# A change to a kernel

A Trainium2 kernel in raw Bass. Each change is traced through the code before it is run; then its result is given, and at the end why.

## The inputs

From the reference program:

~~~python
kernel_name = 'mk_gnn_preln_d2_gnn_r8_844b83'
~~~

The reference program's inputs, by name, type and shape:

~~~text
x: float32 [6250, 512]
src: int32 [100000]
dst: int32 [100000]
edge_attr_8: float32 [100000, 8]
L0_gnn_W: float32 [512, 512]
L0_gnn_b: float32 [512]
L0_gnn_w_att_src: float32 [8, 64]
L0_gnn_w_att_dst: float32 [8, 64]
L1_gnn_W_self: float32 [512, 512]
L1_gnn_W_neigh: float32 [512, 512]
L1_gnn_bias: float32 [512]
L1_gnn_gamma: float32 [512]
L1_gnn_beta: float32 [512]
~~~

## The kernel

This version passes the check below. Parts that the changes do not touch are left out, as marked.

~~~python
import concourse.bass as bass
from concourse import mybir
from contextlib import ExitStack
F32 = mybir.dt.float32
F32R = mybir.dt.float32r
BF16 = mybir.dt.bfloat16
I32 = mybir.dt.int32
ALU = mybir.AluOpType
ACT = mybir.ActivationFunctionType
AX = mybir.AxisListType
N_NODES, N_EDGES, DIM, HEADS = 6250, 100000, 512, 8
HEAD_DIM = DIM // HEADS
P = 128
KC = DIM // P
NT = -(-N_NODES // P)
LAST_ROWS = N_NODES - (NT - 1) * P
CHUNKS = P // HEADS
TILES = -(-N_EDGES // (P * CHUNKS)) * CHUNKS
TPC = TILES // CHUNKS
CHUNK = TPC * P
PAIRS = TILES // 2
LAST_PAIR = (N_EDGES - 1) // (2 * P)
ROWS = TILES // 8
ROW_EDGES = 8 * P
FULL_ROWS = N_EDGES // ROW_EDGES
REST = N_EDGES - FULL_ROWS * ROW_EDGES
FULL_TILES = N_EDGES // P
BUCKETS = NT + 1
PAD_DST = 8000
BIG = 1e38
EPS = 1e-5
SLOPE = 0.2
RING = 8
WEIGHED, WORK = 5, 3
AHEAD = 2
GW = 2 * DIM
EW = HEADS + 1
COUNT_STEPS, PLACE_STEPS = 8, 17
CODE = 512
def wait(eng, sem, value):
    if not (isinstance(value, int) and value <= 0):
        eng.wait_ge(sem, value)
def ring(buf, u, depth, width):
    return buf[:, bass.ds((u % depth) * width, width)]
def gnn_kernel(nc, x, src, dst, dist, w0t, b0, att_src, att_dst, wst, wnt, bias, gamma, beta, out):
    h_tab = nc.dram_tensor("h_tab", (NT * P, DIM), F32).ap()
    es_tab = nc.dram_tensor("es_tab", (NT * P, HEADS), F32).ap()
    x1_tab = nc.dram_tensor("x1_tab", (NT * P, DIM), F32).ap()
    h1_tab = nc.dram_tensor("h1_tab", (NT * P, DIM), F32).ap()
    dst_tab = nc.dram_tensor("dst_tab", (TILES * P, 1), I32).ap()
    src_tab = nc.dram_tensor("src_tab", (TILES * P, 1), I32).ap()
    dist_tab = nc.dram_tensor("dist_tab", (TILES * P, HEADS), F32).ap()
    ctx = ExitStack()
    with ctx:
        def sb(name, shape, dt=F32):
            return ctx.enter_context(nc.sbuf_tensor(name, shape, dt))
        def sem(name):
            return ctx.enter_context(nc.semaphore(name))
# ... lines 59 to 78 left out
        idx_ring = sb("idx_ring", [P, RING * 2], I32)
        xt = [sb(f"xt{k}", [P, DIM]) for k in range(2)]
        hn = [sb(f"hn{k}", [P, DIM]) for k in range(2)]
        hT = [sb(f"hT{k}", [P, DIM]) for k in range(2)]
# ... lines 83 to 110 left out
        ends = sb("ends", [P, 4])
        rows = sb("rows", [1, 4 * P])
        cont = sb("cont", [1, P])
        one = sb("one", [1, P])
# ... lines 115 to 120 left out
        with nc.sbuf_tensor("edf", [P, 2 * CHUNK], F32) as edf:
            pass
        with nc.sbuf_tensor("msg", [P, WEIGHED * GW], F32) as msg:
# ... lines 124 to 129 left out
        ps = [ctx.enter_context(nc.psum_tensor(f"bank{b}", [P, 512], F32)) for b in range(8)]
# ... lines 131 to 154 left out
        b_mm = sem("b_mm"); b_cnt = sem("b_cnt"); b_tr = sem("b_tr"); b_row = sem("b_row"); b_code = sem("b_code")
        x_in = [sem(f"x_in{k}") for k in range(2)]
        h_out = [sem(f"h_out{k}") for k in range(2)]
        es_out = [sem(f"es_out{k}") for k in range(2)]
        a_st = sem("a_st"); a_mv = sem("a_mv"); a_sd = sem("a_sd"); a_rs = sem("a_rs"); a_nm = sem("a_nm")
        a_h0 = sem("a_h0"); a_tr = sem("a_tr"); a_hT = sem("a_hT"); a_mm = sem("a_mm"); a_hb = sem("a_hb")
        a_h = sem("a_h"); a_ms = sem("a_ms"); a_md = sem("a_md"); a_es = sem("a_es"); a_ed = sem("a_ed")
        d_split = sem("d_split")
# ... lines 163 to 196 left out
        def part_of_coef(first, n):
            return coef[:, first:first + n]
# ... lines 199 to 206 left out
        zeros_m = part_of_coef(13 * P, P)
        dst_f, n_above, lo_f, base_f, rank_f, place_f = (part_of_coef(14 * P + q, 1) for q in range(6))
        dst_col, src_col, place_i = (part_of_coef(15 * P + q, 1).bitcast(I32) for q in range(3))
        dist_col = part_of_coef(16 * P, HEADS)
        block = ctx.enter_context(nc.Block())
        def disorder(eng):
            eng.wait_ge(o_flag, 1)
            c = eng.value_load(flag[0:1, 0:1], min_val=0, max_val=N_EDGES)
            return eng.snap(c)
        def sort_tiles(eng, body):
            body(0, P)
            with eng.Fori(1, FULL_TILES) as t:
                body(t, P)
            body(FULL_TILES, N_EDGES - FULL_TILES * P)
        def bounds(eng, d):
            c = eng.value_load(code[0:1, bass.ds(d, 1)], min_val=0, max_val=LAST_PAIR * CODE + LAST_PAIR)
            lo = nc.s_assert_within(c // CODE, 0, LAST_PAIR, skip_runtime_bounds_check_because="a count of pairs")
            hi = nc.s_assert_within(c % CODE, 0, LAST_PAIR, skip_runtime_bounds_check_because="a count of pairs")
            return eng.snap(lo), eng.snap(hi)
        def rest_of(eng, lo, hi, body):
            with eng.If(lo < hi):
                with eng.Fori(lo + 1, hi + 1) as u:
                    body(u)
                eng.nop()
            eng.nop()
        def second_then_rest(eng, lo, hi, second, between, body, after=None, end=None, last=None):
            second_pair = nc.s_assert_within(lo + 1, 1, LAST_PAIR, skip_runtime_bounds_check_because="lo < hi")
            def if_second(step):
                with eng.If(lo < hi):
                    step()
                    eng.nop()
                eng.nop()
            if_second(lambda: second(second_pair))
            between()
            if after:
                if_second(lambda: after(second_pair))
            with eng.If(lo + 1 < hi):
                with eng.Fori(lo + 2, hi + 1) as u:
                    body(u)
                eng.nop()
            eng.nop()
            if end:
                end()
            if last:
                if_second(lambda: last(hi))
        def node_tiles(eng, body, peeled=2):
            for d in range(peeled):
                body(d, d % 2)
            with eng.Fori(peeled // 2, NT // 2 - 1) as j:
                body(2 * j, 0)
                body(2 * j + 1, 1)
            for d in range(NT - 3, NT):
                body(d, d % 2)
        def tiles_by_two(eng, body):
            body(0, 0, 0)
            body(1, 1, 0)
            with eng.Fori(1, NT // 2) as j:
                body(2 * j, 0, j)
                body(2 * j + 1, 1, j)
            body(NT - 1, 0, NT // 2)
        def from_tile(d, first):
            return not isinstance(d, int) or d >= first
        def in_tiles(d):
            return not isinstance(d, int) or 0 <= d < NT
        def tile_done(eng, d, lo, done_f, done_b):
            eng.wait_ge(done_f, d)
            eng.wait_ge(done_b, lo + WORK)
        def slot_free(eng, firsts, u, done_f, done_b):
            wait(eng, done_f, firsts)
            wait(eng, done_b, u)
        def load_row(eng, row, of, signal):
            eng.dma_start(row[:, :], of.rearrange("(a n) -> a n", a=1).to_broadcast([P, DIM])).then_inc(signal, 16)
        @block.sync
        def _(sp):
            def edge_rows(part, of, width, signal, skip=0):
                n, rest = FULL_ROWS * ROW_EDGES * width, REST * width - skip
                sp.dma_start(part[0:FULL_ROWS, :],
                             of[skip:n + skip].rearrange("(r e) -> r e", r=FULL_ROWS)).then_inc(signal, 16)
                sp.dma_start(part[FULL_ROWS:FULL_ROWS + 1, 0:rest],
                             of[n + skip:n + skip + rest].rearrange("(r e) -> r e", r=1)).then_inc(signal, 16)
            sp.dma_start(xt[0][:, :], x[0:P, :]).then_inc(x_in[0], 16)
            sp.wait_ge(padded, 5)
            edge_rows(dst_c, dst, 1, o_in)
            edge_rows(dst_next, dst, 1, o_in, skip=1)
            sp.dma_start(xt[1][:, :], x[P:2 * P, :]).then_inc(x_in[1], 16)
            def edge_loads(dst, src, dist):
                edge_rows(src_c, src, 1, s_ec)
                edge_rows(dist_c, dist.rearrange("e h -> (e h)"), HEADS, s_dist)
                for c in range(CHUNKS):
                    n = min(CHUNK, N_EDGES - c * CHUNK)
                    sp.dma_start(dst_s[c * HEADS:(c + 1) * HEADS, 0:n],
                                 dst[c * CHUNK:c * CHUNK + n].rearrange("(a n) -> a n", a=1)
                                 .to_broadcast([HEADS, n])).then_inc(s_ds, 16)
            def column(of, t, n):
                return of[bass.ds(t * P, n)].rearrange("(p a) -> p a", a=1)
            def feed_count(t, n):
                sp.wait_ge(c_v[0], COUNT_STEPS * t + 1)
                sp.dma_start(dst_col[0:n, :], column(dst, t, n)).then_inc(c_in[0], 16)
            def feed_place(t, n):
                for q in range(3):
                    wait(sp, c_o[q], 16 * t)
                sp.wait_ge(c_v[1], PLACE_STEPS * t + 1)
                sp.dma_start(dst_col[0:n, :], column(dst, t, n)).then_inc(c_in[1], 16)
                sp.dma_start(src_col[0:n, :], column(src, t, n)).then_inc(c_src, 16)
                sp.dma_start(dist_col[0:n, :], dist[bass.ds(t * P, n), :]).then_inc(c_dist, 16)
            fallen = disorder(sp)
            with sp.If(fallen > 0):
                sp.wait_ge(c_pad, 1)
                sort_tiles(sp, feed_count)
                sp.wait_ge(c_start, 1)
                sort_tiles(sp, feed_place)
                for q in range(3):
                    sp.wait_ge(c_o[q], 16 * (FULL_TILES + 1))
                dst_sorted = dst_tab.rearrange("e a -> (e a)")
                edge_rows(dst_c, dst_sorted, 1, s_ec)
                edge_loads(dst_sorted, src_tab.rearrange("e a -> (e a)"), dist_tab)
            with sp.If(fallen < 1):
                sp.sem_inc(s_ec, 32)
                edge_loads(dst, src, dist)
            sp.nop()
            def store(i, k):
                sp.wait_ge(a_h, i + 1)
                sp.dma_start(h_tab[bass.ds(i * P, P), :], ho[k][:, :]).then_inc(h_out[k], 16)
                sp.wait_ge(a_es, i + 1)
                sp.dma_start(es_tab[bass.ds(i * P, P), :], es_st[k][:, :]).then_inc(es_out[k], 16)
            def load(i, k, n=P):
                sp.wait_ge(a_h0, i - 1)
                sp.dma_start(xt[k][0:n, :], x[bass.ds(i * P, n), :]).then_inc(x_in[k], 16)
            with sp.Fori(0, NT // 2 - 1) as j:
                load(2 * j + 2, 0)
                store(2 * j, 0)
                load(2 * j + 3, 1)
                store(2 * j + 1, 1)
            load(NT - 1, 0, LAST_ROWS)
            store(NT - 3, 0)
            store(NT - 2, 1)
            store(NT - 1, 0)
            sp.wait_ge(e_sg, 1)
            def hand(j, k):
                sp.dma_start(st_i[k][:, :], src_g[:, bass.ds(j * CHUNKS, CHUNKS)]).then_inc(st_in[k], 16)
            def move(j, k, n):
                sp.wait_ge(eg_in[k], 16 * CHUNKS * (n + 1))
                sp.dma_start(es_all[:, bass.ds(j * P, P)], es_r[k][:, :]).then_inc(es_mv[k], 16)
            hand(0, 0)
            hand(1, 1)
            sp.wait_ge(e_ev, 20)
            with sp.Fori(0, TPC // 2 - 1) as j:
                move(2 * j, 0, j)
                hand(2 * j + 2, 0)
                move(2 * j + 1, 1, j)
                hand(2 * j + 3, 1)
            move(TPC - 3, 0, TPC // 2 - 1)
            hand(TPC - 1, 0)
            move(TPC - 2, 1, TPC // 2 - 1)
            move(TPC - 1, 0, TPC // 2)
            with sp.Fori(0, PAIRS // RING) as i:
                for k in range(RING):
                    sp.wait_ge(g_in[k], 32 * (i + 1))
                    sp.sem_inc(in0, 1)
            sp.sem_inc(in0, AHEAD - 1)
            sp.dma_start(ws.rearrange("p (k n) -> p k n", k=KC),
                         wst.rearrange("(k p) n -> p k n", p=P)).then_inc(s_w1, 16)
            sp.dma_start(wn.rearrange("p (k n) -> p k n", k=KC),
                         wnt.rearrange("(k p) n -> p k n", p=P)).then_inc(s_w1, 16)
            for row, of in ((row_bias, bias), (row_gamma, gamma), (row_beta, beta)):
                load_row(sp, row, of, s_w1)
            with sp.Fori(0, PAIRS // RING) as i:
                for k in range(RING):
                    sp.wait_ge(g_in[k], 32 * (i + 1) + 32 * (PAIRS // RING))
                    sp.sem_inc(in1, 1)
        @block.gpsimd
        def _(pool):
            pool.memset(ident[:, :], 0.0).then_inc(k_id, 1)
            pool.memset(pick_last[:, :], 0.0).then_inc(k_id, 1)
            pool.iota(iota_i[:, :], pattern=[[1, P]], base=0, channel_multiplier=0).then_inc(k_cst, 1)
            pool.iota(first_i[:, :], pattern=[[P, NT + 1]], base=0, channel_multiplier=0).then_inc(k_cst, 1)
            pool.iota(thr_i[:, :], pattern=[[0, 1]], base=0, channel_multiplier=P).then_inc(k_cst, 1)
            pool.wait_ge(k_id, 2)
            pool.affine_select(out=ident[:, :], in_=ident[:, :], compare_op=ALU.not_equal, fill=1.0, base=0,
                               pattern=[[-1, P]], channel_multiplier=1).then_inc(k_id, 1)
            pool.affine_select(out=pick_last[:, :], in_=pick_last[:, :], compare_op=ALU.not_equal, fill=1.0,
                               base=1 - P, pattern=[[0, 64]], channel_multiplier=1).then_inc(k_id, 1)
            def place(t, n):
                pool.wait_ge(c_v[1], PLACE_STEPS * (t + 1))
                pool.wait_ge(c_src, 16 * (t + 1))
                pool.wait_ge(c_dist, 16 * (t + 1))
                pool.sem_inc(p_go, 1)
                for q, (tab, col) in enumerate(((dst_tab, dst_col), (src_tab, src_col), (dist_tab, dist_col))):
                    pool.indirect_dma_start(tab, bass.IndirectOffsetOnAxis(ap=place_i, axis=0), col,
                                            None).then_inc(c_o[q], 16)
            with pool.If(disorder(pool) > 0):
                sort_tiles(pool, place)
            pool.nop()
            pool.wait_ge(s_row, 48)
            def products(i, k, n):
                pool.wait_ge(a_h, i + 1)
                wait(pool, a_es, i - 1)
                pool.tensor_tensor(ms[k][:, :], ho[k][:, :], row_as[:, :], ALU.mult).then_inc(a_ms, 1)
                wait(pool, a_ed, i - 1)
                pool.tensor_tensor(md[k][:, :], ho[k][:, :], row_ad[:, :], ALU.mult).then_inc(a_md, 1)
            tiles_by_two(pool, products)
            for k in range(2):
                pool.wait_ge(es_out[k], 16 * ((NT + 1 - k) // 2))
            def group(k, n):
                pool.wait_ge(st_in[k], 16 * (n + 1))
                wait(pool, es_mv[k], 16 * n)
                pool.sem_inc(p_go, 1)
                for c in range(CHUNKS):
                    pool.indirect_dma_start(
                        es_r[k][:, c * HEADS:(c + 1) * HEADS], None, es_tab,
                        bass.IndirectOffsetOnAxis(ap=st_i[k][:, c:c + 1], axis=0)).then_inc(eg_in[k], 16)
            group(0, 0)
            group(1, 0)
            with pool.Fori(1, TPC // 2) as j:
                group(0, j)
                group(1, j)
            group(0, TPC // 2)
            def gathers(table, landed, idx_ready, used):
                def pair(i, m):
                    u, k = RING * i + m, m % RING
                    pool.wait_ge(idx_ready, u + 1)
                    wait(pool, used, u + 1 - RING)
                    pool.sem_inc(p_go, 1)
                    for t in range(2):
                        pool.indirect_dma_start(
                            g_ring[:, k * GW + t * DIM:k * GW + (t + 1) * DIM], None, table,
                            bass.IndirectOffsetOnAxis(ap=idx_ring[:, 2 * m + t:2 * m + t + 1], axis=0)
                        ).then_inc(landed[k], 16)
                for m in range(RING):
                    pair(0, m)
                with pool.Fori(1, PAIRS // RING) as i:
                    for m in range(RING):
                        pair(i, m)
            for k in range(2):
                pool.wait_ge(h_out[k], 16 * ((NT + 1 - k) // 2))
            gathers(h_tab, g_in, idx0, msg0)
            for k in range(2):
                pool.wait_ge(h1_out[k], 16 * ((NT + 1 - k) // 2))
            gathers(h1_tab, g_in, idx1, lo1)
        @block.scalar
        def _(act):
            def normalise(i, k, n):
                act.wait_ge(a_mv, i + 1)
                act.activation(sd[k][:, :], mv[k][:, 1:2], ACT.Sqrt, bias=eps_c[:, :]).then_inc(a_sd, 1)
                act.wait_ge(a_nm, i + 1)
                wait(act, a_tr, i - 1)
                act.activation(hn[k][:, :], xt[k][:, :], ACT.Relu, bias=nm[k][:, :],
                               scale=rs[k][:, :]).then_inc(a_h0, 1)
                act.wait_ge(a_tr, i + 1)
                wait(act, a_mm, i - 1)
                act.copy(hT[k][:, :], ps[k][:, :]).then_inc(a_hT, 1)
            act.dma_start(w0[:, :].rearrange("p (k n) -> p k n", k=KC),
                         w0t.rearrange("(k p) n -> p k n", p=P)).then_inc(s_w, 16)
            for row, of in ((row_b0, b0), (row_as, att_src), (row_ad, att_dst)):
                load_row(act, row, of, s_row)
            act.wait_ge(k_cf, 1)
            tiles_by_two(act, normalise)
            def step_d(d, u):
                s = d + u
                act.wait_ge(d_tr, s + 2)
                act.wait_ge(d_mm, s + 1)
                act.copy(ohT_b[:, :], ps[2][:, 0:P].bitcast(BF16)).then_inc(d_cp, 1)
            def tile_d(d, k):
                lo, hi = bounds(act, d)
                step_d(d, lo)
                rest_of(act, lo, hi, lambda u: step_d(d, u))
            act.wait_ge(b_code, 1)
            node_tiles(act, tile_d)
            e_by_group = ex3[:, :, 0:HEADS].rearrange("p (c j) h -> p j c h", j=TPC)
            es_by_group = es_all.rearrange("p (j c h) -> p j c h", c=CHUNKS, h=HEADS)
            act.wait_ge(e_same, 3)
            for g in range(0, TPC, 4):
                m = min(4, TPC - g)
                act.wait_ge(t_x, g // 4 + 1)
                act.copy(e_by_group[:, g:g + m], es_by_group[:, g:g + m])
                act.wait_ge(t_tr, g // 4 + 1)
                act.copy(scan[:, g * P:(g + m) * P], ps[g // 4 % 2][:, 0:m * P]).then_inc(t_cp, 1)
            def stage(u, ready):
                act.copy(idx_ring[:, bass.ds((u % RING) * 2, 2)], src_e[:, bass.ds(2 * u, 2)]).then_inc(ready, 1)
            act.wait_ge(t_v, 22)
            for u in range(RING):
                stage(u, idx0)
            for k in range(2):
                act.dma_start(xt[k][:, :], x[k * P:(k + 1) * P, :]).then_inc(xl[k], 16)
            for g in range(0, TPC, 4):
                act.wait_ge(t_z, g // 4 + 1)
                some = e_by_group[:, g:min(g + 4, TPC)]
                act.activation(some, some, ACT.Exp).then_inc(t_ex, 1)
            def new_pair0(u):
                act.wait_ge(in0, u + 1)
                stage(u + RING, idx0)
            def normalise0(d, k):
                act.wait_ge(f_rr, d + 1)
                wait(act, x1_out[k], 8 * (d - k))
                act.copy(rdeg[:, bass.ds(d, 1)], rr[k][:, HEADS:EW])
                for h in range(HEADS):
                    cols = slice(h * HEAD_DIM, (h + 1) * HEAD_DIM)
                    last = act.activation(hn[k][:, cols], ps[k][:, cols], ACT.Copy, scale=rr[k][:, h:h + 1])
                last.then_inc(f_w, 1)
            def sqrt0(d, k):
                act.wait_ge(f_mv, d + 1)
                act.activation(sd[k][:, :], mv[k][:, 1:2], ACT.Sqrt, bias=eps_c[:, :]).then_inc(f_sd, 1)
                act.dma_start(x1_tab[bass.ds(d * P, P), :], hn[k][:, :]).then_inc(x1_out[k], 16)
            def normed0(d, k):
                act.wait_ge(f_nm, d + 1)
                wait(act, h1_out[k], 8 * (d - k))
                act.activation(ho[k][:, :], hn[k][:, :], ACT.Relu, bias=nm[k][:, :],
                               scale=rs[k][:, :]).then_inc(f_h1, 1)
                act.wait_ge(f_h1, d + 1)
                act.dma_start(h1_tab[bass.ds(d * P, P), :], ho[k][:, :]).then_inc(h1_out[k], 16)
            def tile0(d, k):
                lo, hi = bounds(act, d)
                if from_tile(d, 3):
                    normed0(d - 3, 1 - k)
                if from_tile(d, 1):
                    normalise0(d - 1, 1 - k)
                if from_tile(d, 2):
                    sqrt0(d - 2, k)
                    n = LAST_ROWS if isinstance(d, int) and d == NT - 1 else P
                    act.dma_start(xt[k][0:n, :], x[bass.ds(d * P, n), :]).then_inc(xl[k], 16)
                rest_of(act, lo, hi, lambda u: new_pair0(u + 1))
            new_pair0(0)
# ... lines 529 to 543 left out
            def load_tile(d, k):
                act.dma_start(ho[k][:, :], h1_tab[bass.ds(d * P, P), :]).then_inc(hl[k], 16)
            def load_x1(d, k):
                act.dma_start(xt[k][:, :], x1_tab[bass.ds(d * P, P), :]).then_inc(x1l[k], 16)
            def split(u):
                act.wait_ge(in1, u + 1)
                act.activation(ring(hi_r, u, WORK, GW), ring(g_ring, u, RING, GW), ACT.Copy).then_inc(hi1, 1)
                stage(u + RING, idx1)
            def new_pair1(d, u):
                slot_free(act, d + 1, u, done_f1, done_b1)
                split(u)
            def transposed1(d, k):
                act.wait_ge(m_htr, d + 1)
                wait(act, m_self, d - 1)
                act.copy(hT[k][:, :], ps[4][:, :]).then_inc(m_hT, 1)
                act.wait_ge(m_mtr, d + 1)
                wait(act, m_y, d - 1)
                act.copy(mT[k][:, :], ps[5][:, :]).then_inc(m_mT, 1)
            def mean1(d, k, lo):
                tile_done(act, d + 1, lo, done_f1, done_b1)
                wait(act, m_mtr, d - 1)
                act.activation(hn[k][:, :], ps[k][:, :], ACT.Copy, scale=rdeg[:, bass.ds(d, 1)]).then_inc(m_mn, 1)
            def sqrt1(d, k):
                act.wait_ge(n_mv, d + 1)
                act.activation(sd[k][:, :], mv[k][:, 1:2], ACT.Sqrt, bias=eps_c[:, :]).then_inc(n_sd, 1)
            def normalise1(d, k):
                act.wait_ge(n_nm, d + 1)
                wait(act, y_out[k], 8 * (d - k))
                act.activation(yo[k][:, :], ps[6 + k][:, :], ACT.Identity, bias=nm[k][:, :],
                               scale=rs[k][:, :]).then_inc(n_yn, 1)
            def store1(d, k, n=P):
                act.wait_ge(n_o, d + 1)
                act.dma_start(out[bass.ds(d * P, n), :], yo[k][0:n, :]).then_inc(y_out[k], 16)
            def load_h1(d, k):
                act.dma_start(ho[k][:, :], h1_tab[bass.ds(d * P, P), :]).then_inc(hl[k], 16)
            def load_x1(d, k):
                act.dma_start(xt[k][:, :], x1_tab[bass.ds(d * P, P), :]).then_inc(x1l[k], 16)
            def between1(d, k, lo):
                if in_tiles(d - 4):
                    normalise1(d - 4, k)
                if in_tiles(d - 2):
                    transposed1(d - 2, k)
                    if in_tiles(d):
                        load_h1(d, k)
                if in_tiles(d - 5):
                    store1(d - 5, 1 - k)
                if in_tiles(d - 3):
                    load_x1(d - 3, 1 - k)
                    sqrt1(d - 3, 1 - k)
                if in_tiles(d - 1):
                    mean1(d - 1, 1 - k, lo)
            def tile1(d, k):
                lo, hi = bounds(act, d)
                between1(d, k, lo)
                rest_of(act, lo, hi, lambda u: new_pair1(d, u + 1))
# ... lines 599 to 603 left out
            for d in range(NT, NT + 4):
                between1(d, d % 2, LAST_PAIR)
            store1(NT - 1, 0, LAST_ROWS)
            for k in range(2):
                act.wait_ge(y_out[k], 16 * ((NT + 1 - k) // 2))
            act.wait_ge(s_w1, 80)
        @block.tensor
        def _(pe):
# ... lines 612 to 615 left out
            def count(t, n):
                pe.wait_ge(c_v[0], COUNT_STEPS * t + 7)
                mm(ps[0][:, 0:BUCKETS], lo_hot, hi_hot, start=True, stop=True).then_inc(c_pe[0], 1)
            def look_up(t, n):
                pe.wait_ge(c_v[1], PLACE_STEPS * t + 8)
                mm(ps[0][:, 0:BUCKETS], lo_hot, hi_hot, start=True, stop=True)
                mm(ps[3][:, 0:P], ones_m, diag, start=True, stop=True)
                pe.transpose(ps[1][:, 0:P], lo_hot, ident[:, :]).then_inc(c_pe[1], 1)
                pe.wait_ge(c_v[1], PLACE_STEPS * t + 9)
                mm(ps[2][:, 0:BUCKETS], lo_hotT, table, start=True, stop=True).then_inc(c_pe[1], 1)
            with pe.If(disorder(pe) > 0):
                sort_tiles(pe, count)
                pe.wait_ge(c_v[0], COUNT_STEPS * (FULL_TILES + 1))
# ... lines 629 to 643 left out
            def transpose_in(i, k):
                pe.wait_ge(a_h0, i + 1)
                wait(pe, a_hT, i - 1)
                for c in range(KC):
                    last = pe.transpose(ps[k][:, c * P:(c + 1) * P], hn[k][:, c * P:(c + 1) * P], ident[:, :])
                last.then_inc(a_tr, 1)
            def project(i, k, n):
                if in_tiles(i + 1):
                    transpose_in(i + 1, 1 - k)
                pe.wait_ge(a_hT, i + 1)
                wait(pe, a_hb, i - 1)
                for c in range(KC):
                    last = mm(ps[2 + k][:, :], hT[k][:, c * P:(c + 1) * P], w0[:, c * DIM:(c + 1) * DIM],
                              start=(c == 0), stop=(c == KC - 1))
                last.then_inc(a_mm, 1)
            transpose_in(0, 0)
            tiles_by_two(pe, project)
            pe.wait_ge(s_dist, 32)
            for b in range(8):
# ... lines 663 to 676 left out
            def step_d(d, u):
# ... lines 678 to 686 left out
                for i in range(2):
                    last = mm(ps[3][:, i * 3 * HEADS:(i + 1) * 3 * HEADS], ohT_b[:, i * P:(i + 1) * P],
                              ed3[:, bass.ds(d * 3 * HEADS, 3 * HEADS)], start=True, stop=True)
                last.then_inc(d_mm, 1)
            def tile_d(d, k):
                lo, hi = bounds(pe, d)
                step_d(d, lo)
                rest_of(pe, lo, hi, lambda u: step_d(d, u))
# ... lines 695 to 722 left out
            def add0(k, one_hot, u, t, start):
                mm(ps[k][:, :], one_hot[:, :], msg[:, bass.ds((u % WEIGHED) * GW + t * DIM, DIM)],
                   start=start, stop=True, skip_group_check=True)
                return mm(ps[2 + k][:, 0:EW], one_hot[:, :], ex_buf[:, bass.ds((2 * u + t) * EW, EW)],
                          start=start, stop=True, skip_group_check=True)
            def first0(d, u, k):
                pe.wait_ge(msg0, u + 1)
                pe.wait_ge(hot_f0, d + 1)
                add0(k, oh_first[0], u, 0, True)
                add0(k, oh_first[1], u, 1, False).then_inc(done_f0, 1)
            def step0(u, k):
                pe.wait_ge(msg0, u + 1)
                pe.wait_ge(hot_a0, u)
                add0(k, oh_rest[0], u, 0, False).then_inc(done_a0, 1)
                pe.wait_ge(hot_b0, u)
                add0(k, oh_rest[1], u, 1, False).then_inc(done_b0, 1)
            def tile0(d, k):
                lo, hi = bounds(pe, d)
                wait(pe, f_w, d - 1)
                first0(d, lo, k)
                rest_of(pe, lo, hi, lambda u: step0(u, k))
# ... lines 744 to 748 left out
            def add1(k, one_hot, u, t, start):
                for part in (hi_r, lo_r):
                    last = mm(ps[k][:, :], one_hot[:, :], part[:, bass.ds((u % WORK) * GW + t * DIM, DIM)],
                              start=start and part is hi_r, stop=True, skip_group_check=True)
                return last
            def first1(d, u, k):
                pe.wait_ge(lo1, u + 1)
                pe.wait_ge(hot_f1, d + 1)
                add1(k, ohr_first[0], u, 0, True)
                add1(k, ohr_first[1], u, 1, False).then_inc(done_f1, 1)
            def step1(u, k):
                pe.wait_ge(lo1, u + 1)
                pe.wait_ge(hot_a1, u)
                add1(k, ohr_rest[0], u, 0, False).then_inc(done_a1, 1)
                pe.wait_ge(hot_b1, u)
                add1(k, ohr_rest[1], u, 1, False).then_inc(done_b1, 1)
            def transpose1(d, k):
                pe.wait_ge(hl[k], 8 * (d - k) + 16)
                wait(pe, m_hT, d)
                for c in range(KC):
                    last = pe.transpose(ps[4][:, c * P:(c + 1) * P], ho[k][:, c * P:(c + 1) * P], ident[:, :])
                last.then_inc(m_htr, 1)
                pe.wait_ge(m_mn, d + 1)
                wait(pe, m_mT, d)
                for c in range(KC):
                    last = pe.transpose(ps[5][:, c * P:(c + 1) * P], hn[k][:, c * P:(c + 1) * P], ident[:, :])
                last.then_inc(m_mtr, 1)
            def own1(d, k):
                pe.wait_ge(m_hT, d + 1)
                wait(pe, n_yn, d - 1)
                mm(ps[6 + k][:, :], ones_r, row_bias[0:1, :], start=True, stop=False)
                for c in range(KC):
                    last = mm(ps[6 + k][:, :], hT[k][:, c * P:(c + 1) * P], ws[:, c * DIM:(c + 1) * DIM],
                              start=False, stop=False)
                last.then_inc(m_self, 1)
            def neighbours1(d, k):
                pe.wait_ge(m_mT, d + 1)
                for c in range(KC):
                    last = mm(ps[6 + k][:, :], mT[k][:, c * P:(c + 1) * P], wn[:, c * DIM:(c + 1) * DIM],
                              start=False, stop=(c == KC - 1))
                last.then_inc(m_y, 1)
            def tile1(d, k):
                lo, hi = bounds(pe, d)
                wait(pe, m_mn, d - 1)
                first1(d, lo, k)
                if in_tiles(d - 2):
                    own1(d - 2, k)
                def between():
                    if in_tiles(d - 2):
                        neighbours1(d - 2, k)
                    if in_tiles(d - 1):
                        transpose1(d - 1, 1 - k)
                second_then_rest(pe, lo, hi, lambda u: step1(u, k), between, lambda u: step1(u, k))
# ... lines 802 to 808 left out
        def _(dve):
# ... lines 810 to 831 left out
            def one_hots(q, t, n, per_tile):
                done = [0]
                def step(ins):
                    done[0] += 1
                    ins.then_inc(c_v[q], 1)
                    dve.wait_ge(c_v[q], per_tile * t + done[0])
                if n < P:
                    if q:
                        dve.wait_ge(c_o[0], 16 * t)
                    step(dve.memset(dst_col, NT * P))
                else:
                    step(dve.memset(above[:, BUCKETS:], 0.0))
                dve.wait_ge(c_in[q], 16 * (t + 1))
# ... lines 845 to 851 left out
            def count(t, n):
                step = one_hots(0, t, n, COUNT_STEPS)
                dve.wait_ge(c_pe[0], t + 1)
                step(tt(table, table, ps[0][:, 0:BUCKETS], ALU.add))
            def look_up(t, n):
# ... lines 857 to 868 left out
                step(copy(place_i, place_f))
            with dve.If(disorder(dve) > 0):
                dve.memset(coef[:, :], 0.0).then_inc(o_v, 1)
                dve.wait_ge(o_v, 3)
# ... lines 873 to 880 left out
                dve.wait_ge(o_v, 4)
                dve.tensor_tensor_scan(sums, ones_m[:, 0:BUCKETS], totals, 0.0, ALU.mult, ALU.add).then_inc(o_v, 1)
                dve.wait_ge(o_v, 5)
                tt(sums, sums, totals, ALU.subtract).then_inc(o_v, 1)
                dve.wait_ge(o_v, 6)
                tt(table, sums, ps[1][:, 0:BUCKETS], ALU.add).then_inc(c_start, 1)
                dve.wait_ge(c_start, 1)
                sort_tiles(dve, look_up)
            dve.nop()
            dve.wait_ge(s_ec, 64)
            copy(dst_cf, dst_c).then_inc(e_f, 1)
            copy(src_cf, src_c).then_inc(e_f, 1)
            n = 0
            for part in (dst_e, src_e):
                for q in range(2):
                    dve.wait_ge(e_tr, n + 1)
                    o = part[:, 0:TILES].rearrange("p (a b) -> p b a", b=8)[:, 4 * q:4 * q + 4, :]
                    copy(o, ps[4 + n % 2][:, 0:4 * ROWS].rearrange("p (b a) -> p b a", b=4)).then_inc(e_ev, 1)
                    n += 1
            dve.wait_ge(e_ev, 4)
            copy(src_g[:, :].rearrange("p (j c) -> p j c", c=CHUNKS),
                 src_e[:, 0:TILES].rearrange("p (c j) -> p j c", c=CHUNKS)).then_inc(e_sg, 1)
            dve.wait_ge(s_row, 48)
            def stats(src_t, k, s_st, s_mv, d):
                dve.bn_stats(st[k][:, :], src_t).then_inc(s_st, 1)
                dve.wait_ge(s_st, d + 1)
                dve.sem_inc(v_go, 1)
                dve.bn_aggr(mv[k][:, :], st[k][:, :]).then_inc(s_mv, 1)
            def scale_and_shift(k, s_mv, s_sd, s_rs, s_nm, d):
                dve.wait_ge(s_sd, d + 1)
                dve.reciprocal(rs[k][:, :], sd[k][:, :]).then_inc(s_rs, 1)
                dve.wait_ge(s_rs, d + 1)
                stt(nm[k][:, :], mv[k][:, 0:1], -1.0, rs[k][:, :], ALU.mult, ALU.mult).then_inc(s_nm, 1)
            def moments(i, k, n):
                dve.wait_ge(x_in[k], 16 * (n + 1))
                stats(xt[k][:, :], k, a_st, a_mv, i)
            def shift(i, k):
                wait(dve, a_h0, i - 1)
                scale_and_shift(k, a_mv, a_sd, a_rs, a_nm, i)
            def head_terms(i, k, n):
                dve.wait_ge(a_mm, i + 1)
                wait(dve, h_out[k], 16 * n)
                wait(dve, a_md, i - 1)
                tt(ho[k][:, :], ps[2 + k][:, :], row_b0[:, :], ALU.add).then_inc(a_hb, 1)
                dve.wait_ge(a_hb, i + 1)
                stt(ho[k][:, :], ho[k][:, :], SLOPE, ho[k][:, :], ALU.mult, ALU.max).then_inc(a_h, 1)
            def head_sums(i, k, n):
                dve.wait_ge(a_ms, i + 1)
                wait(dve, es_out[k], 16 * n)
                dve.tensor_reduce(es_st[k][:, :], ms[k][:, :].rearrange("p (h e) -> p h e", h=HEADS), AX.X,
                                  ALU.add).then_inc(a_es, 1)
                dve.wait_ge(a_md, i + 1)
                dve.tensor_reduce(ed_n[:, bass.ds(i * HEADS, HEADS)],
                                  md[k][:, :].rearrange("p (h e) -> p h e", h=HEADS), AX.X, ALU.add).then_inc(a_ed, 1)
            moments(0, 0, 0)
            shift(0, 0)
            moments(1, 1, 0)
            shift(1, 1)
            head_terms(0, 0, 0)
            moments(2, 0, 1)
            head_sums(0, 0, 0)
            shift(2, 0)
            head_terms(1, 1, 0)
            with dve.Fori(1, NT // 2) as j:
                moments(2 * j + 1, 1, j)
                head_sums(2 * j - 1, 1, j - 1)
                shift(2 * j + 1, 1)
                head_terms(2 * j, 0, j)
                moments(2 * j + 2, 0, j + 1)
                head_sums(2 * j, 0, j)
                shift(2 * j + 2, 0)
                head_terms(2 * j + 1, 1, j)
            head_sums(NT - 2, 1, NT // 2 - 1)
            head_terms(NT - 1, 0, NT // 2)
            head_sums(NT - 1, 0, NT // 2)
            for b in range(8):
                for q in range(2):
                    dve.wait_ge(e_tr, n + 1)
                    o = coef[:, 0:TILES * HEADS].rearrange("p (a b h) -> p b h a", b=8, h=HEADS)[:, b, 4 * q:4 * q + 4, :]
                    copy(o, ps[4 + n % 2][:, 0:4 * ROWS].rearrange("p (h a) -> p h a", h=4)).then_inc(e_ev, 1)
                    n += 1
            dve.wait_ge(b_mm, 1)
            ts(below, ps[6][0:64, 0:PAIRS], thr_f[0:64, :], None, ALU.is_lt, ALU.add,
               accum_out=cnt[:, :]).then_inc(b_cnt, 1)
            dve.wait_ge(b_tr, 1)
            copy(bnd_f[:, :], ps[7][0:1, 0:64]).then_inc(b_row, 1)
            dve.wait_ge(b_row, 1)
            stt(code_f[:, 0:63], bnd_f[:, 0:63], float(CODE), bnd_f[:, 1:64], ALU.mult, ALU.add).then_inc(b_row, 1)
            dve.wait_ge(b_row, 2)
            copy(code[:, 0:63], code_f[:, 0:63]).then_inc(b_code, 1)
            parts = ed3[:, :].rearrange("p (d q h) -> p q d h", q=3, h=HEADS)
            nodes = ed_n[:, :].rearrange("p (d h) -> p d h", h=HEADS)
            rest = ed_r[:, :].rearrange("p (d h) -> p d h", h=HEADS)
            dve.wait_ge(a_ed, NT)
            copy(parts[:, 0], nodes).then_inc(d_split, 1)
            dve.wait_ge(d_split, 1)
            tt(rest, nodes, parts[:, 0], ALU.subtract).then_inc(d_split, 1)
            dve.wait_ge(d_split, 2)
            copy(parts[:, 1], rest).then_inc(d_split, 1)
            dve.wait_ge(d_split, 3)
            tt(rest, rest, parts[:, 1], ALU.subtract).then_inc(d_split, 1)
            dve.wait_ge(d_split, 4)
            copy(parts[:, 2], rest).then_inc(d_split, 1)
            dve.wait_ge(s_ds, 16 * CHUNKS)
            tt(same[:, 1:CHUNK], dst_s[:, 1:CHUNK], dst_s[:, 0:CHUNK - 1], ALU.is_equal).then_inc(e_same, 1)
            copy(ends[:, 2:3], dst_s[:, 0:1])
            copy(ends[:, 3:4], dst_s[:, CHUNK - 1:CHUNK]).then_inc(e_same, 1)
            dve.wait_ge(e_same, 1)
            ts(same[:, 1:CHUNK], same[:, 1:CHUNK], 2 * BIG, -BIG, ALU.mult, ALU.add).then_inc(e_same, 1)
            dve.memset(same[:, 0:1], BIG)
            dve.memset(same[:, CHUNK:CHUNK + 1], BIG)
            dve.wait_ge(e_tr, 20)
            dve.memset(ed_e, 0.0).then_inc(d_zero, 1)
            dve.memset(ex3[:, :, HEADS:EW], 1.0)
            dve.memset(coef[:, TILES * HEADS:], 0.0)
            def new_numbers(d, k):
                ts(iod[k][:, :], iota_f[:, :], first_f[:, bass.ds(d, 1)], None, ALU.add).then_inc(numbers, 1)
            def wait_numbers(walk, d):
                dve.wait_ge(numbers, walk * NT + d + 1)
            def one_hot(o, k, u, t):
                return ts(o, iod[k][:, :], dst_e[:, bass.ds(2 * u + t, 1)], None, ALU.is_equal)
            def hot_d(d, u, k):
                dve.wait_ge(d_tr, d + u + 1)
                one_hot(oh_b[:, 0:P], k, u, 0)
                one_hot(oh_b[:, P:2 * P], k, u, 1).then_inc(d_oh, 1)
            def add_d(s, u):
                dve.wait_ge(d_mm, s + 2)
                wait(dve, d_add, s)
                dve.tensor_reduce(red[:, :].rearrange("p (i h) -> p i h", i=2),
                                  ps[3][:, 0:6 * HEADS].rearrange("p (i q h) -> p i h q", i=2, q=3), AX.X,
                                  ALU.add).then_inc(d_red, 1)
                dve.wait_ge(d_red, s + 2)
                o = ed_e[:, bass.ds(2 * u * HEADS, 2 * HEADS)]
                tt(o, o, red[:, :], ALU.add).then_inc(d_add, 1)
            def tile_d(d, k):
                lo, hi = bounds(dve, d)
                new_numbers(d, k)
                wait_numbers(0, d)
                hot_d(d, lo, k)
                if not isinstance(d, int) or d >= 1:
                    add_d(d + lo - 1, lo)
                def body(u):
                    hot_d(d, u, k)
                    add_d(d + u - 1, u - 1)
                rest_of(dve, lo, hi, body)
            dve.sem_inc(d_red, 1)
            dve.wait_ge(d_zero, 1)
# ... lines 1028 to 1036 left out
            def forward_piece(g):
                dve.wait_ge(t_cp, g // 4 + 1)
                cols = slice(g * P, min(g + 4, TPC) * P)
                dve.tensor_tensor_scan(fwd[:, cols], same[:, cols], scan[:, cols],
                                       fwd[:, g * P - 1:g * P] if g else -BIG, ALU.min, ALU.max).then_inc(t_f, 1)
                dve.wait_ge(t_f, g // 4 + 1)
            for g in range(0, TPC, 4):
# ... lines 1044 to 1055 left out
            def link(ins):
                v[0] += 1
                ins.then_inc(t_v, 1)
                dve.wait_ge(t_v, v[0])
            def forward(initial):
                return dve.tensor_tensor_scan(fwd, same[:, 0:CHUNK], scan[:, :], initial, ALU.min, ALU.max)
            def backward(o, initial):
                return dve.tensor_tensor_scan(o[:, ::-1], same[:, CHUNK:0:-1], fwd[:, ::-1], initial, ALU.min, ALU.max)
# ... lines 1064 to 1068 left out
            dve.wait_ge(t_pe, 1)
            link(copy(rows[:, :], ps[2][0:1, :]))
            first_mx, last_mx, first_d, last_d = (rows[:, q * P:(q + 1) * P] for q in range(4))
            link(tt(cont[:, HEADS:P], first_d[:, HEADS:P], last_d[:, 0:P - HEADS], ALU.is_equal))
            link(ts(cont[:, HEADS:P], cont[:, HEADS:P], 2 * BIG, -BIG, ALU.mult, ALU.add))
# ... lines 1074 to 1099 left out
            def weights(g):
                sel = slice(g, min(g + 4, TPC))
                dve.wait_ge(t_ex, g // 4 + 1)
                tt(coef_by_group[:, sel], coef_by_group[:, sel], e_by_group[:, sel], ALU.mult).then_inc(t_co, 1)
# ... lines 1104 to 1113 left out
            def weigh(u):
                dve.wait_ge(in0, u + 1)
                tt(ring(msg, u, WEIGHED, GW).rearrange("p (a e) -> p a e", e=HEAD_DIM),
                   ring(g_ring, u, RING, GW).rearrange("p (a e) -> p a e", e=HEAD_DIM),
                   coef[:, bass.ds(2 * u * HEADS, 2 * HEADS)].unsqueeze(2).to_broadcast([P, 2 * HEADS, HEAD_DIM]),
                   ALU.mult).then_inc(msg0, 1)
            def hot_first(walk, d, u, k, bufs, ready, done):
                wait(dve, done, d)
                wait_numbers(walk, d)
                one_hot(bufs[0][:, :], k, u, 0)
                one_hot(bufs[1][:, :], k, u, 1).then_inc(ready, 1)
            def hot_rest(u, k, bufs, ready_a, ready_b, done_a, done_b):
                dve.wait_ge(done_a, u)
                one_hot(bufs[0][:, :], k, u, 0).then_inc(ready_a, 1)
                dve.wait_ge(done_b, u - 1 + WORK)
                one_hot(bufs[1][:, :], k, u, 1).then_inc(ready_b, 1)
            def divisors0(d, k, lo):
                tile_done(dve, d + 1, lo, done_f0, done_b0)
                ts(r9[k][:, :], ps[2 + k][:, 0:EW], 0.5, None, ALU.max).then_inc(f_r9, 1)
                dve.wait_ge(f_r9, d + 1)
                wait(dve, f_w, d - 1)
                dve.reciprocal(rr[k][:, :], r9[k][:, :]).then_inc(f_rr, 1)
            def moments0(d, k):
                dve.wait_ge(f_w, d + 1)
                dve.wait_ge(xl[k], 8 * (d - k) + 16)
                tt(hn[k][:, :], hn[k][:, :], xt[k][:, :], ALU.add).then_inc(f_x1, 1)
                dve.wait_ge(f_x1, d + 1)
                stats(hn[k][:, :], k, f_st, f_mv, d)
            def shift0(d, k):
                wait(dve, f_h1, d - 1)
                scale_and_shift(k, f_mv, f_sd, f_rs, f_nm, d)
            def tile0(d, k):
                lo, hi = bounds(dve, d)
                def hots(u):
                    hot_rest(u, k, oh_rest, hot_a0, hot_b0, done_a0, done_b0)
                def between():
                    if from_tile(d, 1):
                        divisors0(d - 1, 1 - k, lo)
                    if from_tile(d, 2):
                        moments0(d - 2, k)
                    if in_tiles(d + 1):
                        new_numbers(d + 1, 1 - k)
                def end():
                    if in_tiles(d + 1):
                        hot_first(1, d + 1, hi, 1 - k, oh_first, hot_f0, done_f0)
                    if from_tile(d, 2):
                        shift0(d - 2, k)
                def body(u):
                    hots(u)
                    weigh(u + AHEAD - 1)
                second_then_rest(dve, lo, hi, hots, between, body, end=end, last=lambda u: weigh(u + AHEAD))
            for u in range(AHEAD + 1):
                weigh(u)
# ... lines 1167 to 1174 left out
            def new_pair1(u):
                dve.wait_ge(hi1, u + 1)
                tt(ring(lo_r, u, WORK, GW), ring(g_ring, u, RING, GW), ring(hi_r, u, WORK, GW).bitcast(F32),
                   ALU.subtract).then_inc(lo1, 1)
            def moments1(d, k):
                dve.wait_ge(m_y, d + 1)
                stats(ps[6 + k][:, :], k, n_st, n_mv, d)
            def final1(d, k):
                dve.wait_ge(n_yn, d + 1)
                tt(yo[k][:, :], yo[k][:, :], row_gamma[:, :], ALU.mult).then_inc(n_g, 1)
                dve.wait_ge(n_g, d + 1)
                tt(yo[k][:, :], yo[k][:, :], row_beta[:, :], ALU.add).then_inc(n_b, 1)
                dve.wait_ge(n_b, d + 1)
                dve.wait_ge(x1l[k], 8 * (d - k) + 16)
                tt(yo[k][:, :], yo[k][:, :], xt[k][:, :], ALU.add).then_inc(n_o, 1)
            def between1(d, k):
                if in_tiles(d - 3):
                    moments1(d - 3, 1 - k)
                if in_tiles(d - 4):
                    final1(d - 4, k)
                if in_tiles(d - 3):
                    scale_and_shift(1 - k, n_mv, n_sd, n_rs, n_nm, d - 3)
            def tile1(d, k):
                lo, hi = bounds(dve, d)
                def hots(u):
                    hot_rest(u, k, ohr_rest, hot_a1, hot_b1, done_a1, done_b1)
                def body(u):
                    hots(u)
                    new_pair1(u + 1)
                def between():
                    between1(d, k)
                    if in_tiles(d + 1):
                        if from_tile(d, 1):
                            tile_done(dve, d, lo, done_f1, done_b1)
                        new_numbers(d + 1, 1 - k)
                        hot_first(2, d + 1, hi, 1 - k, ohr_first, hot_f1, done_f1)
                second_then_rest(dve, lo, hi, hots, between, body, after=lambda u: new_pair1(u + 1))
            dve.memset(ones_r, 1.0).then_inc(m_one, 1)
            for u in range(2):
# ... lines 1214 to 1219 left out
def kernel(x, src, dst, edge_attr_8, L0_gnn_W, L0_gnn_b, L0_gnn_w_att_src, L0_gnn_w_att_dst,
           L1_gnn_W_self, L1_gnn_W_neigh, L1_gnn_bias, L1_gnn_gamma, L1_gnn_beta):
    import numpy as np
    import concourse.bacc as bacc
    from concourse.bass_utils import run_bass_kernel_spmd
    arrays = {
# ... lines 1226 to 1233 left out
    args = [nc.dram_tensor(k, a.shape, mybir.dt.from_np(a.dtype), kind="ExternalInput").ap()
            for k, a in arrays.items()]
    out = nc.dram_tensor("out", (N_NODES, DIM), F32, kind="ExternalOutput").ap()
# ... lines 1237 to 1239 left out
~~~

## The check

Each version is built for the chip and then run in the instruction-level simulator with its race detector on. The run must end, and the outputs must be finite and agree with the reference within bounds. A version can fail by a data race, a semaphore race, a deadlock, NaN or inf, wrong values, a read of memory that it has not written, or a refusal by the build. The simulator fills memory that was never written with NaN and refuses most reads of bytes that still belong to an earlier tile.

## Change 1, to the kernel above

~~~diff
--- before.py
+++ after.py
@@ -258,12 +258,13 @@
             for d in range(NT - 3, NT):
                 body(d, d % 2)
         def tiles_by_two(eng, body):
-            body(0, 0, 0)
-            body(1, 1, 0)
-            with eng.Fori(1, NT // 2) as j:
+            for i in range(4):
+                body(i, i % 2, i // 2)
+            with eng.Fori(2, NT // 2 - 1) as j:
                 body(2 * j, 0, j)
                 body(2 * j + 1, 1, j)
-            body(NT - 1, 0, NT // 2)
+            for i in range(NT - 3, NT):
+                body(i, i % 2, i // 2)
         def from_tile(d, first):
             return not isinstance(d, int) or d >= first
         def in_tiles(d):
@@ -329,17 +330,9 @@
                 sp.dma_start(h_tab[bass.ds(i * P, P), :], ho[k][:, :]).then_inc(h_out[k], 16)
                 sp.wait_ge(a_es, i + 1)
                 sp.dma_start(es_tab[bass.ds(i * P, P), :], es_st[k][:, :]).then_inc(es_out[k], 16)
-            def load(i, k, n=P):
-                sp.wait_ge(a_h0, i - 1)
-                sp.dma_start(xt[k][0:n, :], x[bass.ds(i * P, n), :]).then_inc(x_in[k], 16)
-            with sp.Fori(0, NT // 2 - 1) as j:
-                load(2 * j + 2, 0)
+            with sp.Fori(0, NT // 2) as j:
                 store(2 * j, 0)
-                load(2 * j + 3, 1)
                 store(2 * j + 1, 1)
-            load(NT - 1, 0, LAST_ROWS)
-            store(NT - 3, 0)
-            store(NT - 2, 1)
             store(NT - 1, 0)
             sp.wait_ge(e_sg, 1)
             def hand(j, k):
@@ -455,6 +448,10 @@
                 act.wait_ge(a_tr, i + 1)
                 wait(act, a_mm, i - 1)
                 act.copy(hT[k][:, :], ps[k][:, :]).then_inc(a_hT, 1)
+                if in_tiles(i + 2):
+                    rows = LAST_ROWS if isinstance(i, int) and i + 2 == NT - 1 else P
+                    act.wait_ge(a_h0, i + 1)
+                    act.dma_start(xt[k][0:rows, :], x[bass.ds((i + 2) * P, rows), :]).then_inc(x_in[k], 16)
             act.dma_start(w0[:, :].rearrange("p (k n) -> p k n", k=KC),
                          w0t.rearrange("(k p) n -> p k n", p=P)).then_inc(s_w, 16)
             for row, of in ((row_b0, b0), (row_as, att_src), (row_ad, att_dst)):
@@ -932,26 +929,19 @@
                 dve.wait_ge(a_md, i + 1)
                 dve.tensor_reduce(ed_n[:, bass.ds(i * HEADS, HEADS)],
                                   md[k][:, :].rearrange("p (h e) -> p h e", h=HEADS), AX.X, ALU.add).then_inc(a_ed, 1)
+            def tile_a(i, k, n):
+                head_terms(i, k, n)
+                if in_tiles(i + 2):
+                    moments(i + 2, k, n + 1)
+                if in_tiles(i - 1):
+                    head_sums(i - 1, 1 - k, n - 1 + k)
+                if in_tiles(i + 2):
+                    shift(i + 2, k)
             moments(0, 0, 0)
             shift(0, 0)
             moments(1, 1, 0)
             shift(1, 1)
-            head_terms(0, 0, 0)
-            moments(2, 0, 1)
-            head_sums(0, 0, 0)
-            shift(2, 0)
-            head_terms(1, 1, 0)
-            with dve.Fori(1, NT // 2) as j:
-                moments(2 * j + 1, 1, j)
-                head_sums(2 * j - 1, 1, j - 1)
-                shift(2 * j + 1, 1)
-                head_terms(2 * j, 0, j)
-                moments(2 * j + 2, 0, j + 1)
-                head_sums(2 * j, 0, j)
-                shift(2 * j + 2, 0)
-                head_terms(2 * j + 1, 1, j)
-            head_sums(NT - 2, 1, NT // 2 - 1)
-            head_terms(NT - 1, 0, NT // 2)
+            tiles_by_two(dve, tile_a)
             head_sums(NT - 1, 0, NT // 2)
             for b in range(8):
                 for q in range(2):
~~~

### Trace

1. Hunks in order.
 - `tiles_by_two`: peels tiles 0..3 and 46..48 and loops over `j` in `Fori(2, NT // 2 - 1)`. Its callers are pool `products`, act `normalise`, pe `project` and now dve `tile_a`.
 - SP: the `load` helper goes, with its wait on `a_h0`. Stores of `ho`/`es_st` run as 24 pairs plus one.
 - ACT `normalise`: gains a load of `xt[k]` for tile i+2, with `x_in[k]`.
 - DVE: the hand-written order becomes `tile_a`, which touches `ho`, `st`, `mv`, `rs`, `nm`, `es_st`, `ed_n` and their semaphores.

2. Coverage of `tiles_by_two`. NT = ceil(6250/128) = 49, NT//2 = 24, LAST_ROWS = 106. The peel gives (0,0,0), (1,1,0), (2,0,1), (3,1,1). `j` runs 2..22, so tiles 4..45. The tail gives (46,0,23), (47,1,23), (48,0,24). Every tile occurs once, with k = i%2 and n = i//2.

3. `in_tiles` is true for any register value. Does the loop ever reach past the end? The largest looped i is 45, so `i + 2` = 47 and `project`'s `i + 1` = 46. Static 46 gives 48, 47 gives 49 and is skipped, and 48 is skipped. For `i - 1` the only bad case is static 0, which `0 <= d` rejects. The x read at i = 45 ends at 47*128+128 = 6144, below 6250; at i = 46 `rows` is 106 and the read ends at exactly 6250.

4. SP stores. `Fori(0, NT // 2)` covers tiles 0..47 and `store(NT - 1, 0)` covers 48. The final counts, `h_out[0]` = 400 and `h_out[1]` = 384, equal `16 * ((NT + 1 - k) // 2)` in pool's waits. The removed wait `sp.wait_ge(a_h0, i - 1)` guarded only the `xt` write: each store has its own `a_h` and `a_es` wait, and `hand` waits on `e_sg`.

5. ACT load, write after read on `xt[k]`. Readers of tile i are `bn_stats` on DVE and the Relu on ACT. ACT is pipelined, so issue order alone would not do; `act.wait_ge(a_h0, i + 1)` waits for the Relu's completion. `bn_stats` completes before `dve.wait_ge(s_st, d + 1)` lets `bn_aggr` go, whose `a_mv` ACT waited for at the top of `normalise`. Both readers are therefore ordered before the DMA is issued. An HWDGE DMA from ACT is legal, and ACT already issues the w0 load.

6. The name `rows` is also an SBUF tensor. The assignment is inside `normalise`, so it is local there; the DVE code's `rows[:, :]` reads the outer name. No clash.

7. Semaphore `x_in[k]` is now raised from two queues. Can a mixture satisfy a wait? The Trainium skill's DMA page warns that two DMAs in flight on one semaphore can fill each other's count. SP's load of tile 0 makes `x_in[0]` 16; `moments(0,0,0)` waits for 16, and ACT's load of tile 2 comes after `a_mv` ≥ 1 and `a_h0` ≥ 1. So tile 0 has landed before tile 2 is issued, and likewise for each later pair. For the last, tiles 0,2,..,48 make 25 loads, 400, and `moments(48, 0, 24)` waits for 16*25 = 400. At most one is in flight per slot.

8. The partial tile 48 leaves rows 106..127 of `xt[0]` holding tile 46's data, which was written and finite. Later `xl` loads of `xt` are issued by ACT after all its normalise waits, so they follow the last readers.

9. DVE order: `head_terms(i)`, `moments(i+2)`, `head_sums(i-1)`, `shift(i+2)`. The change from before is that head_sums lags one tile. Arguments: `n - 1 + k` gives, for i=1, 0 (tile 0); i=4, 1 (tile 3); i=5, 2 (tile 4); i=47, 23 (tile 46); i=48, 23 (tile 47). The closing `head_sums(48, 0, 24)` stays. `a_ed` reaches 49, as `dve.wait_ge(a_ed, NT)` needs.

10. Write after read on `ho[k]` in `head_terms(i)`. The DMA reader is covered by `h_out[k]` ≥ 16n, which is all earlier stores of that slot. Pool's md product of i-2 is covered by `a_md` ≥ i-1. Is the ms product still covered, given the lag? `head_sums(i-2)` runs in tile i-1 and waits `a_ms` ≥ i-1, before `head_terms(i)`. Covered.

11. Pool's reuse of `ms[k]`, `md[k]` at i waits for `a_es` and `a_ed` ≥ i-1, meaning head_sums(i-2), done in DVE tile i-1. So products(i) needs DVE tile i-1 plus `head_terms(i)`; neither needs products(i). `head_sums(i-1)` needs products(i-1), which needs only head_sums(i-3). No cycle.

12. SP against DVE. `store(i)` now blocks on `a_es` ≥ i+1, raised in DVE tile i+1. `head_terms(i+1)` wants the h store of i-1; SP reaches it after store(i-2)'s `a_es` ≥ i-1, raised by head_sums(i-2) in tile i-1. Already past. At i+1 = 48: the store of 46 needs head_sums(45), which ran in tile 46. `head_sums(i-1)` wants `es_out` of i-3, whose `a_es` came in tile i-2. At the end, `es_out[1]` ≥ 368 is 23 stores, tiles 1..45. No cycle.

13. The main ring. `head_terms(i)` waits `a_mm` ≥ i+1. PE's project(i) first transposes i+1, needing `a_h0` ≥ i+2, hence shift(i+1), which DVE ran in tile i-1 (shift(1) before the loop for i=0). `moments(i+2)` wants the load issued at the end of normalise(i), after `a_tr` ≥ i+1 and `a_mm` ≥ i-1; both held once `a_mm` ≥ i+1. `shift(i+2)` wants `a_sd` ≥ i+3: ACT must finish normalise(i+1), needing `a_tr` ≥ i+2 and `a_mm` ≥ i, both met. Its new wait on `a_h0` is for its own earlier Relu. First trip, i=0: project(0) needs normalise(1), supplied by shift(1); load 2 follows `a_tr` ≥ 1. The ring turns.

14. DVE buffers `st`, `mv`, `rs`, `nm`, `sd`. `bn_stats(i+2)` overwrites `st[k]` last read by `bn_aggr(i)`: `a_mv` → Sqrt → `a_sd`, waited in shift(i). `bn_aggr(i+2)` overwrites `mv[k]`, read by the `nm` instruction of i: `a_nm` → Relu → `a_h0` → `a_tr`, `a_hT` → `a_mm`, waited in `head_terms(i)`. The Sqrt reader is covered by `a_sd`. `rs`/`nm` rewrites wait on `a_h0` ≥ i+1. `sd[k]` is rewritten after ACT saw `a_nm` ≥ i+1, which follows the reciprocal.

15. PSUM: `ps[2+k]` is rewritten after `a_hb` ≥ i-1 and `ps[k]` after `a_hT`; these lines are unchanged and i still advances by one.

16. The omitted lines of kernel, look_up, one_hots and step_d are not needed for these hazards, apart from unseen buffer declarations. Weighing: no fault was found. The riskiest new access is ACT's DMA write of `xt[k]`, closed by `act.wait_ge(a_h0, i + 1)` together with the `a_mv` wait. The forecast is a pass.

Verdict before the run: it passes the check (chance of passing: 91 in 100).

### Result

The version passed the check.

## Why change 1 passed

A near version deadlocked:

~~~text
DeadlockException: Deadlock detected!
simulate(): machine quiescent with 6 timeline(s) still parked — deadlock:
  Core 0: DVE waits for SP, SP waits for DVE.
  The program has branches, so an instruction said to be still to come may never run.
  Core 0: DVE is stuck at I-7083 (TensorReduce, kernel.py:927): es_out1 (Sem127) is 0 and must be >= 16. SP I-224 (DMACopy, kernel.py:332) would add 16, but comes 1 instruction after I-11637, where SP is stuck.
  Core 0: SP is stuck at I-11637 (FusedRegOps, just before kernel.py:332): a_es (Sem141) is 1 and must be >= 2. DVE I-7083 (TensorReduce, kernel.py:927) would add 1, but DVE is stuck at it; 5 more instructions would add to it.
[cut]
~~~

From that version to this one:

~~~diff
--- before.py
+++ after.py
@@ -259,7 +259,7 @@
                 body(d, d % 2)
         def tiles_by_two(eng, body):
-            body(0, 0, 0)
-            body(1, 1, 0)
-            with eng.Fori(1, NT // 2 - 1) as j:
+            for i in range(4):
+                body(i, i % 2, i // 2)
+            with eng.Fori(2, NT // 2 - 1) as j:
                 body(2 * j, 0, j)
                 body(2 * j + 1, 1, j)
@@ -935,5 +935,5 @@
                     moments(i + 2, k, n + 1)
                 if in_tiles(i - 1):
-                    head_sums(i - 1, 1 - k, n - k)
+                    head_sums(i - 1, 1 - k, n - 1 + k)
                 if in_tiles(i + 2):
                     shift(i + 2, k)
~~~

The easiest place to break is the count passed to `head_sums` in `tile_a`. `head_sums` waits `wait(dve, es_out[k], 16 * n)` before it rewrites `es_st[k]`, so n must not exceed the number of earlier tiles in that slot, (i-1)//2. This rule comes from the code: SP issues the es store of a tile only after `sp.wait_ge(a_es, i + 1)`, which that tile's own `head_sums` raises.

`n - 1 + k` gives 0 at i = 1, 0 at i = 2, 1 at i = 3 and 1 at i = 4, which is right each time. The near version's `n - k` gives -1 at i = 1, so `wait` drops it. At i = 2 it gives 1: `head_sums` of tile 1 then wants `es_out[1]` ≥ 16, which only the store of tile 1 itself can supply.

The message shows this pair: DVE is at I-7083 with es_out1 at 0, needing 16, and SP waits for a_es, at 1, to reach 2. The wider peel also differs, but tile 2 has n = 1 and k = 0 either way, so it does not bear on the fault.

The moved loads hold through `act.wait_ge(a_h0, i + 1)` together with the `a_mv` wait.

On a chip. No chip run of this version is shown, and a pass in the simulator leaves that open.

The trace in hindsight. The forecast was right. Step 9 decided it: its recounted arguments (0, 1, 2, 23, 23) are each (i-1)//2, and step 12 showed the matching stores already released. Step 11 is false in "needs only head_sums(i-3)": `products` of tile i-1 also waits `pool.wait_ge(a_h, i + 1)`, that is `head_terms(i-1)`. DVE ran that in tile i-1, so the conclusion stands. The pass settles the ring of step 13 and the shared `x_in` counts of step 7 for the simulator. Step 16 names some of the left-out lines; apart from the buffer declarations it mentions, which the trace takes to be separate per slot (in steps 10, 11 and 14, for example), no step rests on them.

To carry over. When a store-back wait's count is rederived because a stage now lags by one tile, compute it for the first even and odd tiles and check that it counts only earlier stores of that slot, not the tile's own store.
